# A change to a kernel

A Trainium2 kernel in raw Bass. Each change is traced through the code before it is run; then its result is given, and at the end why.

## The inputs

From the reference program:

~~~python
kernel_name = 'mk_adaln_ffn_d1_seqx_r4_30d875'
~~~

The reference program's inputs, by name, type and shape:

~~~text
x: float32 [2, 1024, 256]
cond_1024: float32 [2, 256]
L0_cond_weight: float32 [256, 256]
L0_ffn_router_w: float32 [8, 256]
L0_ffn_router_b: float32 [8]
L0_ffn_lang_w: float32 [4, 256]
L0_ffn_lang_b: float32 [4]
L0_ffn_w1: float32 [8, 256, 1024]
L0_ffn_b1: float32 [8, 1024]
L0_ffn_w2: float32 [8, 1024, 256]
L0_ffn_b2: float32 [8, 256]
~~~

## The kernel

This version passes the check below. Parts that the changes do not touch are left out, as marked.

~~~python
from contextlib import ExitStack
import concourse.bass as bass
from concourse import mybir
F32, F16, I32, U32 = mybir.dt.float32, mybir.dt.float16, mybir.dt.int32, mybir.dt.uint32
ALU, ACT, AX = mybir.AluOpType, mybir.ActivationFunctionType, mybir.AxisListType
RED = bass.bass_isa.ReduceOp
P = 128
NB, SEQ, D = 2, 1024, 256
E, L, F = 8, 4, 1024
NR = E + L
N = NB * SEQ
T = N // P
TB = T // NB
K = 2
NT = N * K // P + E - 1
KD, KF = D // P, F // P
GH = KF // 2
ROW = D + E
EPS = 1e-8
# ... lines 20 to 29 stand in the diff
C_GELU, C_H, C_O, C_P, NCUR = KF, KF + 1, KF + 2, KF + 3, KF + 4
def adaln_moe(nc, x, cond, cw, rw, rb, lw, lb, w1, b1, w2, b2, out):
    y_rows = nc.dram_tensor("y_rows", (N + P, ROW), F32, kind="Internal").ap()
    x_tiles = x.rearrange("b (t p) d -> p (b t) d", p=P)
    w1_v = w1.rearrange("e (k p) f -> e p k f", p=P)
    w2_v = w2.rearrange("e (c p) d -> e p c d", p=P)
    ctx = ExitStack()
    with ctx:
        def sb(name, shape, dt=F32):
            return ctx.enter_context(nc.sbuf_tensor(name, shape, dt))
        def sem(name):
            return ctx.enter_context(nc.semaphore(name))
        wsp = sb("wsp", [P, E, 4 * HALF], F16)
        stage = sb("stage", [P, SLOTS, HALF])
        pay = sb("pay", [P, T * ROW])
        onehot = sb("onehot", [P, K * T * P], F16)
        b2bc = sb("b2bc", [P, E, D])
        tilehot = sb("tilehot", [P, K * T, NT], F16)
        rows = sb("rows", [P, RING, ROW])
        scratch = wsp[:, E - 2, :].bitcast(F32)
        xin = wsp[:, E - 1, :].bitcast(F32).rearrange("p (t d) -> p t d", t=T)
# ... lines 51 to 55 left out
        W = carve(KD * D).rearrange("p (k d) -> p k d", k=KD)
        WT = carve(KD * D).rearrange("p (o i) -> p o i", o=KD)
# ... lines 58 to 60 left out
        ident = sb("ident", [P, P])
        tri = sb("tri", [P, P], F16)
        ones = sb("ones", [P, P], F16)
        iota = sb("iota", [P, P], I32)
        first = sb("first", [P, E], I32)
        home = sb("home", [P, E], I32)
        tok1 = sb("tok1", [P, T], I32)
        padi = sb("padi", [P, 1], I32)
        padf = sb("padf", [P, 1])
        tiles_i = sb("tiles_i", [1, NT - E, E], I32)
        te = sb("te", [1, NT], I32)
        condT = sb("condT", [P, KD, NB])
        ys = sb("ys", [P, KD, NB])
        ysq = sb("ysq", [P, KD, NB])
        RL = sb("RL", [NR, D])
        biasr = sb("biasr", [P, NR])
        R = sb("R", [P, KD, NR])
        Rd = sb("Rd", [P, NB, KD, NR])
        dv = sb("dv", [P, 5, KD * NB])
        dcol = sb("dcol", [P, KD, NB])
        b1r = sb("b1r", [E * KF, P])
        tab = sb("tab", [P, E, NCUR])
        cur = sb("cur", [P, RING, NCUR])
# ... lines 84 to 106 stand in the diff
        slot = sb("slot", [P, K, T])
        sloti = sb("sloti", [P, 3, K * T], I32)
        idx = sb("idx", [P, NT], U32)
        padv = sb("padv", [P, NT])
        warm = sb("warm", [P, 1])
# ... lines 112 to 122 left out
        eq, r2, oh = share(T, E), share(T, E), share(K, T, E)
        payv = pay[:, :].rearrange("p (t r) -> p t r", t=T)
        h32 = pay[:, 0:2 * GH * P].rearrange("p (g n) -> p g n", g=2)
        hsp = pay[:, 2 * GH * P:2 * GH * P + NH * GH * P].bitcast(F16).rearrange(
            "p (h s c n) -> p h s c n", h=NH, s=2, c=GH)
        ohv = onehot[:, :].rearrange("p (c s) -> p c s", s=P)
        xsp = onehot[:, 0:RING * 2 * D].rearrange("p (r s k n) -> p r s k n", r=RING, s=2, k=KD)
# ... lines 130 to 136 stand in the diff
        wt_psum = sem("wt_psum"); wt_ready = sem("wt_ready"); rb_psum = sem("rb_psum")
        sq_ready = sem("sq_ready"); v_psum = sem("v_psum"); v_ready = sem("v_ready"); v_root = sem("v_root")
        d_ready = sem("d_ready"); rd_ready = sem("rd_ready"); d_psum = sem("d_psum"); wr_psum = sem("wr_psum")
        wp_ready = sem("wp_ready"); b1_ready = sem("b1_ready"); b1_max = sem("b1_max")
        xt_psum = sem("xt_psum"); xt_ready = sem("xt_ready"); y_psum = sem("y_psum"); y_ready = sem("y_ready")
        y_sq = sem("y_sq"); ym_ready = sem("ym_ready"); y_max = sem("y_max")
        lang_in = sem("lang_in"); lang_exp = sem("lang_exp"); gap_in = sem("gap_in"); gap_exp = sem("gap_exp")
        picked = sem("picked"); p_ready = sem("p_ready"); ranked = sem("ranked"); hot_ready = sem("hot_ready")
        mapped = sem("mapped"); idx_ready = sem("idx_ready"); te_ready = sem("te_ready")
        w_sq = sem("w_sq"); w_max = sem("w_max"); w_scaled = sem("w_scaled"); w_hi = sem("w_hi"); w_split = sem("w_split")
        tab_ready = sem("tab_ready")
        dve_step = sem("dve_step")
# ... lines 149 to 189 stand in the diff
            g.memset(ident[:, :], 0.0).then_inc(consts, 1)
            g.memset(tri[:, :], 1.0).then_inc(consts, 1)
            g.memset(ones[:, :], 1.0).then_inc(consts, 1)
            g.iota(iota[:, :], pattern=[[1, P]], base=0, channel_multiplier=0).then_inc(consts, 1)
            g.iota(first[:, :], pattern=[[-1, E]], base=E, channel_multiplier=0).then_inc(consts, 1)
            g.iota(home[:, :], pattern=[[P, E]], base=0, channel_multiplier=0).then_inc(consts, 1)
            g.iota(tok1[:, :], pattern=[[P, T]], base=1, channel_multiplier=1).then_inc(consts, 1)
            g.iota(padi[:, :], pattern=[[0, 1]], base=N + 1, channel_multiplier=1).then_inc(consts, 1)
# ... lines 198 to 227 stand in the diff
                                     ).then_inc(gathered[j % RING], 16)
            pool.wait_ge(y_written, 16)
            pool.wait_ge(pads_out, 32)
            pool.wait_ge(idx_ready, 1)
            for j in range(RING):
# ... lines 233 to 241 stand in the diff
                g.indirect_dma_start(out=out, out_offset=bass.IndirectOffsetOnAxis(ap=idx[:, j:j + 1], axis=0),
                                     in_=outb[:, j % RING, :], in_offset=None,
                                     compute_op=ALU.add).then_inc(added, 16)
            pool.wait_ge(added, 16 * NT)
# ... lines 246 to 266 stand in the diff
                    last = mm(ps[:, 3, b * D + o * P:b * D + (o + 1) * P],
                              dcol[:, o, b:b + 1].broadcast_to([P, P]), ident[:, :], start=True, stop=True)
            last.then_inc(d_psum, 1)
            pe.wait_ge(rd_ready, 1)
            pe.wait_ge(wt_ready, 1)
            for b in range(NB):
                for k in range(KD):
                    for o in range(KD):
                        last = mm(ps[:, 4, (b * KD + k) * NR:(b * KD + k + 1) * NR], WT[:, o, k * P:(k + 1) * P],
                                  Rd[:, b, o, :], start=(o == 0), stop=(o == KD - 1))
            last.then_inc(wr_psum, 1)
            def transpose_x(t):
                if t % 4 == 0:
                    pe.wait_ge(x_in[t // 4], 16)
                if t >= 2:
                    pe.wait_ge(xt_ready, t - 1)
                for k in range(KD):
# ... lines 284 to 291 stand in the diff
                if t >= 2:
                    pe.wait_ge(y_ready, t - 1)
                for k in range(KD):
                    last = mm(ps[:, t % 2, 0:D + NR], xT[:, t % 2, k * P:(k + 1) * P], Wp[:, t // TB, k, :],
                              start=(k == 0), stop=(k == KD - 1))
                last.then_inc(y_psum, 1)
            pe.wait_ge(picked, 1)
            mm(ps[:, 2, 0:T * E], tri[:, :], M16[:, :, :].rearrange("p t e -> p (t e)"), start=True, stop=False)
            for t in range(T - 1):
                mm(ps[:, 2, (t + 1) * E:T * E].rearrange("p (a e) -> p a e", e=E), ones[:, :],
# ... lines 302 to 309 stand in the diff
                pe.wait_ge(gathered[u % RING], 16 * (i + 1 + u // RING))
                if not (isinstance(j, int) and j == 0):
                    pe.wait_ge(x_split, j)
# ... lines 313 to 383 stand in the diff
                    act.wait_ge(y_psum, t - 1)
                a.activation(xT[:, t % 2, :], ps[:, 5 + t % 2, 0:D], ACT.Copy).then_inc(xt_ready, 1)
                if t % 4 == 3:
                    c = t // 4
                    act.wait_ge(y_ready, t + 1)
# ... lines 389 to 422 stand in the diff
            steps = [0]
            def step(ins):
# ... lines 425 to 440 stand in the diff
            step(v.tensor_tensor(dv[:, 4, :], dv[:, 3, :], dv[:, 0, :], ALU.mult))
            step(v.tensor_scalar(dv[:, 3, :], dv[:, 4, :], -0.5, 1.5, ALU.mult, ALU.add))
            dve.wait_ge(v_ready, 1)
            v.tensor_tensor(dcol[:, :, :].rearrange("p o b -> p (o b)"), dv[:, 2, :], dv[:, 3, :],
                            ALU.mult).then_inc(d_ready, 1)
            dve.wait_ge(d_ready, 1)
            for b in range(NB):
                last = v.tensor_tensor(Rd[:, b, :, :], R[:, :, :], dcol[:, :, b:b + 1].broadcast_to([P, KD, NR]), ALU.mult)
            last.then_inc(rd_ready, 1)
            dve.wait_ge(d_psum, 1)
            for b in range(NB):
# ... lines 452 to 487 stand in the diff
            dve.wait_ge(y_ready, T)
            step(v.tensor_reduce(s1[:, 0, :], lang, AX.X, ALU.max))
            v.tensor_tensor(lpp[:, :, 0:L], lang, over(s1[:, 0, :], L), ALU.subtract).then_inc(lang_in, 1)
            dve.wait_ge(y_sq, 4)
            v.tensor_reduce(ysm[:, :], ysum[:, :], AX.X, ALU.max).then_inc(ym_ready, 1)
# ... lines 493 to 497 left out
            for q in range(E // L):
                last = v.scalar_tensor_tensor(out=route[:, :, q * L:(q + 1) * L], in0=le[:, :, :], scalar=0.1,
# ... lines 500 to 517 left out
            step(v.tensor_scalar(s1[:, 0, :], s1[:, 5, :], 1.0, None, ALU.add))
            step(v.reciprocal(s1[:, 1, :], s1[:, 0, :]))
            step(v.tensor_tensor(s1[:, 2, :], s1[:, 5, :], s1[:, 1, :], ALU.mult))
            step(v.tensor_tensor(eq[:, :, :], oh[:, 0, :, :], over(s1[:, 1, :], E), ALU.mult))
            step(v.tensor_tensor(r2[:, :, :], oh[:, 1, :, :], over(s1[:, 2, :], E), ALU.mult))
            v.tensor_tensor(payv[:, :, D:ROW], eq[:, :, :], r2[:, :, :], ALU.add).then_inc(p_ready, 1)
# ... lines 524 to 547 stand in the diff
            for k in range(K):
# ... lines 549 to 645 stand in the diff
        "L0_ffn_w1", "L0_ffn_b1", "L0_ffn_w2", "L0_ffn_b2"]
def kernel(**inputs):
    import numpy as _np
    import concourse.bacc as _bacc
# ... lines 650 to 661 left out
~~~

## The check

Each version is built for the chip and then run in the instruction-level simulator with its race detector on. The run must end, and the outputs must be finite and agree with the reference within bounds. A version can fail by a data race, a semaphore race, a deadlock, NaN or inf, wrong values, a read of memory that it has not written, or a refusal by the build. The simulator fills memory that was never written with NaN and refuses most reads of bytes that still belong to an earlier tile.

## Change 1, to the kernel above

~~~diff
--- before.py
+++ after.py
@@ -20,10 +20,15 @@
 HALF = KD * F
 SLOTS = 4
 RING = 3
+LAST = NT // RING - 1
+EARLY = 6
+PEELED = 2
 NH = 2 * RING
 BIG = 1e30
 FIELD_SCALE = 268 - 64
 FIELD_GELU = 27
+FIELD_MAX = 254
+ULP = float(1 << 23)
 FIELD_H = 389 - 128
 FIELD_HB = 267
 FIELD_O = 113 + 64
@@ -84,23 +89,23 @@
         wsum = sb("wsum", [P, 2 * E])
         wmax = sb("wmax", [P, 2 * E])
         wt = sb("wt", [P, 2 * E], I32)
-        wfield = sb("wfield", [P, 2 * E], I32)
         wscale = sb("wscale", [P, 2 * E])
         ysum = sb("ysum", [P, T // 4])
         ysm = sb("ysm", [P, 1])
         ymax = sb("ymax", [P, 1])
         yt = sb("yt", [P, 1], I32)
-        yfield = sb("yfield", [P, 1], I32)
         yscale = sb("yscale", [P, 1])
         bmx = sb("bmx", [P, E])
         bmax = sb("bmax", [P, E])
         bfield = sb("bfield", [P, E], I32)
-        fld = sb("fld", [P, 4, E])
-        fldi = sb("fldi", [P, 3, E], I32)
+        fld = sb("fld", [P, 2, E])
+        nfb = sb("nfb", [P, E])
+        yg = sb("yg", [P, 2])
         s1 = sb("s1", [P, 8, T])
         M16 = sb("M16", [P, T, E], F16)
         Mt = sb("Mt", [P, E], F16)
-        tl = sb("tl", [P, 6, E])
+        tl = sb("tl", [P, 4, L + E])
+        base = sb("base", [P, 3, E])
         tli = sb("tli", [P, 2, E], I32)
         cmp = sb("cmp", [1, NT - E, E])
         tef = sb("tef", [1, NT - E])
@@ -130,7 +135,7 @@
         outb = onehot[:, RING * 2 * D:RING * 4 * D].bitcast(F32).rearrange("p (r n) -> p r n", r=RING)
         ps = ctx.enter_context(nc.psum_tensor("ps", [P, 8, 512], F32))
         HB, OB, XB, MB = 0, 3, 6, 7
-        consts = sem("consts"); small_in = sem("small_in"); x_in = [sem(f"x_in{c}") for c in range(4)]
+        consts = sem("consts"); small_in = sem("small_in"); cond_in = sem("cond_in"); x_in = [sem(f"x_in{c}") for c in range(4)]
         w_in = [sem(f"w_in{i}") for i in range(SLOTS)]
         b2_in = sem("b2_in"); pads_out = sem("pads_out"); x_copied = sem("x_copied"); y_written = sem("y_written")
         zero_ready = sem("zero_ready")
@@ -149,41 +154,52 @@
         gathered = [sem(f"gathered{r}") for r in range(RING)]
         t_done = sem("t_done"); x_hi = sem("x_hi"); x_split = sem("x_split")
         l1_done = sem("l1_done"); gelu_done = sem("gelu_done"); h_hi = sem("h_hi"); h_split = sem("h_split")
-        l2_done = sem("l2_done"); o_read = sem("o_read"); o_ready = sem("o_ready"); added = sem("added")
+        l2_done = sem("l2_done"); o_sum = sem("o_sum"); o_read = sem("o_read"); o_ready = sem("o_ready"); added = sem("added")
+        def parts_of(n):
+            e = n // 2
+            if n % 2 == 0:
+                return [wsp[:, e, s * HALF:(s + 1) * HALF].rearrange("p (c d) -> p c d", d=D) for s in range(2)]
+            both = wsp[:, e, 2 * HALF:4 * HALF].rearrange("p (c s d) -> p c s d", c=KF, s=2)
+            return [both[:, :, s, :] for s in range(2)]
+        def staged(n):
+            return stage[:, n % SLOTS, :].rearrange("p (c d) -> p c d", d=D)
         def expert_of(eng, j):
+            if isinstance(j, int) and j < E:
+                return j
             return eng.value_load(te[0:1, bass.ds(j, 1)], min_val=0, max_val=E - 1)
         block = ctx.enter_context(nc.Block())
         @block.sync
         def _(sp):
-            sp.dma_start(W, cw.rearrange("(k p) d -> p k d", p=P)).then_inc(small_in, 16)
+            sp.dma_start(W, cw.rearrange("(k p) d -> p k d", p=P)).then_inc(cond_in, 16)
             for b in range(NB):
                 for k in range(KD):
                     sp.dma_start(condT[:, k, b:b + 1],
-                                 cond[b, k * P:(k + 1) * P].rearrange("(p a) -> p a", a=1)).then_inc(small_in, 16)
+                                 cond[b, k * P:(k + 1) * P].rearrange("(p a) -> p a", a=1)).then_inc(cond_in, 16)
             sp.dma_start(RL[0:E, :], rw).then_inc(small_in, 16)
             sp.dma_start(RL[E:NR, :], lw).then_inc(small_in, 16)
+            sp.dma_start(b1r[:, :], b1.rearrange("e (c p) -> (e c) p", p=P)).then_inc(small_in, 16)
             sp.dma_start(biasr[:, 0:E], rb.rearrange("(a n) -> a n", a=1).broadcast_to([P, E])).then_inc(small_in, 16)
             sp.dma_start(biasr[:, E:NR], lb.rearrange("(a n) -> a n", a=1).broadcast_to([P, L])).then_inc(small_in, 16)
-            sp.dma_start(b1r[:, :], b1.rearrange("e (c p) -> (e c) p", p=P)).then_inc(small_in, 16)
-            for c in range(4):
-                sp.dma_start(xin[:, 4 * c:4 * c + 4, :], x_tiles[:, 4 * c:4 * c + 4, :]).then_inc(x_in[c], 16)
-            for n in range(2 * E):
+            def load_weights(n):
                 if n >= SLOTS:
                     sp.wait_ge(w_split, n - SLOTS + 1)
                 src = (w1_v if n % 2 == 0 else w2_v)[n // 2]
                 dst = stage[:, n % SLOTS, :].rearrange("p (k f) -> p k f", k=KD if n % 2 == 0 else KF)
                 sp.dma_start(dst, src).then_inc(w_in[n % SLOTS], 16)
-                if n == 3:
+            for n in range(EARLY + SLOTS):
+                load_weights(n)
+                if n == 7:
                     sp.wait_ge(zero_ready, 1)
                     sp.dma_start(y_rows[N:N + P, :], rows[:, 0, :]).then_inc(pads_out, 16)
                     sp.dma_start(out[N:N + P, :], rows[:, 0, 0:D]).then_inc(pads_out, 16)
-                    sp.dma_start(out[0:N, :], x.rearrange("b s d -> (b s) d")).then_inc(x_copied, 16)
-                if n == 9:
-                    sp.wait_ge(p_ready, 1)
-                    sp.dma_start(y_rows[0:N, :].rearrange("(t p) r -> p t r", p=P), payv).then_inc(y_written, 16)
-                    sp.wait_ge(idx_ready, 1)
-                    sp.dma_start(b2bc[:, :, :].rearrange("p e d -> p (e d)"),
-                                 b2.rearrange("(a e) d -> a (e d)", a=1).broadcast_to([P, E * D])).then_inc(b2_in, 16)
+            sp.wait_ge(p_ready, 1)
+            sp.dma_start(y_rows[0:N, :].rearrange("(t p) r -> p t r", p=P), payv).then_inc(y_written, 16)
+            sp.dma_start(out[0:N, :], x.rearrange("b s d -> (b s) d")).then_inc(x_copied, 16)
+            sp.wait_ge(idx_ready, 1)
+            sp.dma_start(b2bc[:, :, :].rearrange("p e d -> p (e d)"),
+                         b2.rearrange("(a e) d -> a (e d)", a=1).broadcast_to([P, E * D])).then_inc(b2_in, 16)
+            for n in range(EARLY + SLOTS, 2 * E):
+                load_weights(n)
         @block.gpsimd
         def _(pool):
             g = nc.gpsimd
@@ -198,30 +214,32 @@
             g.iota(tiles_i[:, :, :], pattern=[[1, NT - E], [0, E]], base=0, channel_multiplier=0).then_inc(consts, 1)
             g.iota(te[:, 0:E], pattern=[[1, E]], base=0, channel_multiplier=0).then_inc(consts, 1)
             g.memset(lpp[:, :, L:L + 1], 0.0).then_inc(consts, 1)
+            g.memset(tl[:, :, 0:L], 0.0).then_inc(consts, 1)
             g.memset(rows[:, 0, :], 0.0).then_inc(zero_ready, 1)
-            pool.wait_ge(consts, 11)
+            pool.wait_ge(consts, 12)
             g.affine_select(out=ident[:, :], in_=ident[:, :], compare_op=ALU.not_equal, fill=1.0, base=0,
                             pattern=[[-1, P]], channel_multiplier=1).then_inc(consts, 1)
             g.affine_select(out=tri[:, :], in_=tri[:, :], compare_op=ALU.is_gt, fill=0.0, base=0,
                             pattern=[[1, P]], channel_multiplier=-1).then_inc(consts, 1)
             g.tensor_copy(padf[:, :], padi[:, :]).then_inc(consts, 1)
-            def split_hi(n):
-                e, o = n // 2, (n % 2) * 2 * HALF
+            def largest(n):
                 pool.wait_ge(w_sq, n + 1)
                 g.partition_all_reduce(wmax[:, n:n + 1], wsum[:, n:n + 1], P, RED.max).then_inc(w_max, 1)
-                if e == E - 2 and n % 2 == 0:
+            def split_hi(n):
+                if n + 1 < 2 * E:
+                    largest(n + 1)
+                if n == 2 * (E - 2):
                     pool.wait_ge(y_psum, T)
                 pool.wait_ge(w_scaled, n + 1)
-                g.tensor_scalar(wsp[:, e, o:o + HALF], stage[:, n % SLOTS, :], wscale[:, n:n + 1], 1.0,
+                g.tensor_scalar(parts_of(n)[0], staged(n), wscale[:, n:n + 1], 1.0,
                                 ALU.mult, ALU.mult).then_inc(w_hi, 1)
             pool.wait_ge(b1_ready, 1)
             g.partition_all_reduce(bmax[:, :], bmx[:, :], P, RED.max).then_inc(b1_max, 1)
-            for n in range(6):
+            largest(0)
+            for n in range(EARLY):
                 split_hi(n)
             pool.wait_ge(ym_ready, 1)
             g.partition_all_reduce(ymax[:, :], ysm[:, :], P, RED.max).then_inc(y_max, 1)
-            for n in range(6, 2 * E):
-                split_hi(n)
             def gather(j):
                 g.indirect_dma_start(out=rows[:, j % RING, :], out_offset=None, in_=y_rows,
                                      in_offset=bass.IndirectOffsetOnAxis(ap=idx[:, j:j + 1], axis=0)
@@ -233,9 +251,12 @@
                 gather(j)
             pool.wait_ge(x_copied, 16)
             for j in range(NT):
-                if j + RING < NT:
-                    pool.wait_ge(x_split, j + 1)
-                    gather(j + RING)
+                for n in range(EARLY + 2 * j, min(EARLY + 2 * j + 2, 2 * E)):
+                    split_hi(n)
+                for q in ([RING, RING + 1] if j == 0 else [j + RING + 1]):
+                    if q < NT:
+                        pool.wait_ge(x_split, q - RING + 1)
+                        gather(q)
                 pool.wait_ge(o_ready, j + 1)
                 if j:
                     pool.wait_ge(added, 16 * j)
@@ -246,21 +267,22 @@
         @block.tensor
         def _(pe):
             mm, tr = nc.tensor.matmul, nc.tensor.transpose
-            pe.wait_ge(consts, 14)
-            pe.wait_ge(small_in, 16 * 10)
+            pe.wait_ge(consts, 15)
+            pe.wait_ge(cond_in, 16 * 5)
             for o in range(KD):
                 for k in range(KD):
                     last = tr(ps[:, 0, (o * KD + k) * P:(o * KD + k + 1) * P], W[:, k, o * P:(o + 1) * P], ident[:, :])
             last.then_inc(wt_psum, 1)
-            for k in range(KD):
-                tr(ps[:, 1, k * NR:(k + 1) * NR], RL[:, k * P:(k + 1) * P], ident[0:NR, 0:NR])
-            tr(ps[:, 1, 64:64 + E * KF], b1r[:, :], ident[0:E * KF, 0:E * KF]).then_inc(rb_psum, 1)
             pe.wait_ge(sq_ready, 1)
             for o in range(KD):
                 for k in range(KD):
                     last = mm(ps[:, 2, o * NB:(o + 1) * NB], Wsq[:, k, o * P:(o + 1) * P], ysq[:, k, :],
                               start=(k == 0), stop=(k == KD - 1))
             last.then_inc(v_psum, 1)
+            pe.wait_ge(small_in, 16 * 5)
+            for k in range(KD):
+                tr(ps[:, 1, k * NR:(k + 1) * NR], RL[:, k * P:(k + 1) * P], ident[0:NR, 0:NR])
+            tr(ps[:, 1, 64:64 + E * KF], b1r[:, :], ident[0:E * KF, 0:E * KF]).then_inc(rb_psum, 1)
             pe.wait_ge(d_ready, 1)
             for b in range(NB):
                 for o in range(KD):
@@ -284,8 +306,9 @@
                     last = tr(ps[:, 5 + t % 2, k * P:(k + 1) * P], xin[:, t, k * P:(k + 1) * P], ident[:, :])
                 last.then_inc(xt_psum, 1)
             transpose_x(0)
-            pe.wait_ge(wp_ready, 1)
             for t in range(T):
+                if t % TB == 0:
+                    pe.wait_ge(wp_ready, t // TB + 1)
                 if t + 1 < T:
                     transpose_x(t + 1)
                 pe.wait_ge(xt_ready, t + 1)
@@ -302,8 +325,8 @@
                    M16[:, t:t + 1, :].broadcast_to([P, T - 1 - t, E]), start=False, stop=(t == T - 2))
             mm(ps[:, 3, 0:E], ones[:, :], Mt[:, :], start=True, stop=True).then_inc(ranked, 1)
             for c in range(K * T):
-                if c % T == 0:
-                    pe.wait_ge(hot_ready, c // T + 1)
+                if c == 0:
+                    pe.wait_ge(hot_ready, 1)
                 last = mm(ps[:, MB, 0:NT], ohv[:, c, :], tilehot[:, c, :], start=(c == 0), stop=(c == K * T - 1))
             last.then_inc(mapped, 1)
             def transpose_rows(j, i, u):
@@ -313,71 +336,80 @@
                 for k in range(KD):
                     last = tr(ps[:, XB, k * P:(k + 1) * P], rows[:, u % RING, k * P:(k + 1) * P], ident[:, :])
                 last.then_inc(t_done, 1)
-            def up(j, u):
-                e = expert_of(pe, j)
-                pe.wait_ge(w_split, 2 * e + 1)
-                pe.wait_ge(x_split, j + 1)
-                for gg in range(2):
-                    n = 2 * u + gg
-                    if not (isinstance(j, int) and 2 * j + gg < RING):
-                        pe.wait_ge(gelu_done, 2 * j + gg - 2)
-                    for c in range(GH):
-                        cc = gg * GH + c
-                        steps = [(w, s, k) for w, s in ((0, 0), (0, 1), (1, 0)) for k in range(KD)]
-                        for q, (w, s, k) in enumerate(steps):
-                            o = w * HALF + k * F + cc * P
-                            last = mm(ps[:, HB + n % RING, c * P:(c + 1) * P],
-                                      wsp[:, bass.ds(e, 1), o:o + P].rearrange("p a f -> p (a f)"),
-                                      xsp[:, u % RING, s, k, :], start=(q == 0), stop=(q == len(steps) - 1))
-                    last.then_inc(l1_done, 1)
-            def down(j, u):
-                e = expert_of(pe, j)
-                pe.wait_ge(w_split, 2 * e + 2)
-                if not (isinstance(j, int) and j < RING):
-                    pe.wait_ge(o_read, j - RING + 1)
-                for c in range(KF):
-                    if c % GH == 0:
-                        pe.wait_ge(h_split, 2 * j + c // GH + 1)
-                    for s, w in ((0, 0), (0, 1), (1, 0)):
-                        o = (2 + w) * HALF + c * D
-                        last = mm(ps[:, OB + u % RING, 0:D], hsp[:, (2 * u + c // GH) % NH, s, c % GH, :],
-                                  wsp[:, bass.ds(e, 1), o:o + D].rearrange("p a f -> p (a f)"),
-                                  start=(c == 0 and s == 0 and w == 0), stop=(c == KF - 1 and s == 1))
-                last.then_inc(l2_done, 1)
-            pe.wait_ge(te_ready, 1)
+            def blocks(uj, uu, ue, gg, dj, du, de, dg):
+                if uj is not None:
+                    if isinstance(uj, int) and uj < E:
+                        pe.wait_ge(w_split, 2 * uj + 1)
+                    pe.wait_ge(x_split, uj + 1)
+                    if not (isinstance(uj, int) and 2 * uj + gg < RING):
+                        pe.wait_ge(gelu_done, 2 * uj + gg - 2)
+                if dj is not None:
+                    if isinstance(dj, int) and dj < E:
+                        pe.wait_ge(w_split, 2 * dj + 2)
+                    if dg == 0 and not (isinstance(dj, int) and dj < RING):
+                        pe.wait_ge(o_read, dj - RING + 1)
+                    pe.wait_ge(h_split, 2 * dj + dg + 1)
+                up_last = down_last = None
+                for c in range(GH):
+                    if uj is not None:
+                        steps = [(0, 0, 0), (0, 0, 1), (0, 1, 0), (0, 1, 1), (1, 0, 0), (1, 1, 0)]
+                        for q, (w, k, s) in enumerate(steps):
+                            o = w * HALF + k * F + (gg * GH + c) * P
+                            up_last = mm(ps[:, HB + (2 * uu + gg) % RING, c * P:(c + 1) * P],
+                                         wsp[:, bass.ds(ue, 1), o:o + P].rearrange("p a f -> p (a f)"),
+                                         xsp[:, uu % RING, s, k, :], start=(q == 0), stop=(q == len(steps) - 1))
+                    if dj is not None:
+                        cc = dg * GH + c
+                        for s, width in ((0, 2 * D), (1, D)):
+                            o = 2 * HALF + cc * 2 * D
+                            down_last = mm(ps[:, OB + du % RING, 0:width], hsp[:, (2 * du + dg) % NH, s, c, :],
+                                           wsp[:, bass.ds(de, 1), o:o + width].rearrange("p a f -> p (a f)"),
+                                           start=(cc == 0 and s == 0), stop=(cc == KF - 1 and s == 1))
+                if uj is not None:
+                    up_last.then_inc(l1_done, 1)
+                if dj is not None and dg == 1:
+                    down_last.then_inc(l2_done, 1)
+            def turn(j, i, u, e_before, e_now, e_next, first=False, turned=True):
+                if turned:
+                    transpose_rows(j + 2, i, u + 2)
+                down = (None, 0, 0, 0) if first else (j - 1, u - 1 + RING, e_before, 1)
+                blocks(j + 1, u + 1, e_next, 0, *down)
+                blocks(j + 1, u + 1, e_next, 1, j, u, e_now, 0)
             transpose_rows(0, 0, 0)
             transpose_rows(1, 0, 1)
-            up(0, 0)
-            for u in range(RING):
-                transpose_rows(u + 2, 0, u + 2)
-                up(u + 1, u + 1)
-                down(u, u)
-            with pe.Fori(1, NT // RING - 1) as i:
+            for gg in range(2):
+                blocks(0, 0, 0, gg, None, 0, 0, 0)
+            for j in range(PEELED * RING):
+                turn(j, j // RING, j % RING, j - 1, j, j + 1, first=(j == 0))
+            pe.wait_ge(te_ready, 1)
+            pe.wait_ge(w_split, 2 * E)
+            with pe.Fori(PEELED, LAST) as i:
+                before, now = expert_of(pe, RING * i - 1), expert_of(pe, RING * i)
                 for u in range(RING):
-                    transpose_rows(RING * i + u + 2, i, u + 2)
-                    up(RING * i + u + 1, u + 1)
-                    down(RING * i + u, u)
-            i = NT // RING - 1
-            transpose_rows(NT - 1, i, 2)
-            up(NT - 2, 1)
-            down(NT - 3, 0)
-            up(NT - 1, 2)
-            down(NT - 2, 1)
-            down(NT - 1, 2)
+                    after = expert_of(pe, RING * i + u + 1)
+                    turn(RING * i + u, i, u, before, now, after)
+                    before, now = now, after
+            j = RING * LAST
+            es = [expert_of(pe, q) for q in range(j - 1, NT)]
+            turn(j, LAST, 0, es[0], es[1], es[2])
+            turn(j + 1, LAST, 1, es[1], es[2], es[3], turned=False)
+            blocks(None, 0, 0, 0, j + 1, 1, es[2], 1)
+            for dg in range(2):
+                blocks(None, 0, 0, 0, j + 2, 2, es[3], dg)
         @block.scalar
         def _(act):
             a = nc.scalar
+            for c in range(4):
+                act.dma_start(xin[:, 4 * c:4 * c + 4, :], x_tiles[:, 4 * c:4 * c + 4, :]).then_inc(x_in[c], 16)
             act.wait_ge(wt_psum, 1)
             a.activation(WT.rearrange("p o i -> p (o i)"), ps[:, 0, :], ACT.Copy).then_inc(wt_ready, 1)
             act.wait_ge(v_ready, 1)
             a.activation(dv[:, 1, :], dv[:, 0, :], ACT.Sqrt).then_inc(v_root, 1)
             def square_weights(n):
-                e, o = n // 2, (n % 2) * 2 * HALF + HALF
                 act.wait_ge(w_in[n % SLOTS], 16 * (n // SLOTS + 1))
-                if e >= E - 2:
+                if n // 2 >= E - 2:
                     act.wait_ge(y_psum, T)
-                a.activation(wsp[:, e, o:o + HALF], stage[:, n % SLOTS, :], ACT.Square,
-                             accum_out=wsum[:, n:n + 1]).then_inc(w_sq, 1)
+                a.activation(parts_of(n)[1], staged(n), ACT.Square, accum_out=wsum[:, n:n + 1]).then_inc(w_sq, 1)
             for t in range(T):
                 act.wait_ge(xt_psum, t + 1)
                 if t >= 2:
@@ -389,34 +421,35 @@
                     a.activation(ohv[:, 8 * c:8 * c + 8, :].rearrange("p (t b) s -> p t (b s)", b=2),
                                  payv[:, 4 * c:4 * c + 4, 0:D], ACT.Square,
                                  accum_out=ysum[:, c:c + 1]).then_inc(y_sq, 1)
-                if t in (2, 4, 6, 8, 10, 12):
-                    square_weights(t // 2 - 1)
+                if t % 2 == 1 and t >= 3:
+                    square_weights((t - 3) // 2)
             act.wait_ge(lang_in, 1)
             a.activation(le[:, :, :], lpp[:, :, 0:L], ACT.Exp).then_inc(lang_exp, 1)
-            for n in (6, 7):
-                square_weights(n)
             act.wait_ge(gap_in, 1)
             a.activation(s1[:, 5, :], s1[:, 4, :], ACT.Exp).then_inc(gap_exp, 1)
-            for n in range(8, 2 * E):
-                square_weights(n)
             a.activation(warm[:, :], s1[:, 4, 0:1], ACT.Gelu)
-            def gelus(j, u):
-                act.wait_ge(x_split, j + 1)
+            square_weights(7)
+            def gelus(j, u, gg):
+                n = 2 * u + gg
+                if gg == 0:
+                    act.wait_ge(x_split, j + 1)
+                act.wait_ge(l1_done, 2 * j + gg + 1)
+                if not (isinstance(j, int) and j == 0):
+                    act.wait_ge(h_split, 2 * j + gg - 1)
+                for c in range(GH):
+                    cc = gg * GH + c
+                    last = a.activation(h32[:, gg, c * P:(c + 1) * P], ps[:, HB + n % RING, c * P:(c + 1) * P],
+                                        ACT.Gelu, bias=cur[:, u, cc:cc + 1], scale=cur[:, u, C_GELU:C_GELU + 1])
+                last.then_inc(gelu_done, 1)
+            for j in range(PEELED * RING):
                 for gg in range(2):
-                    n = 2 * u + gg
-                    act.wait_ge(l1_done, 2 * j + gg + 1)
-                    if not (isinstance(j, int) and j == 0):
-                        act.wait_ge(h_split, 2 * j + gg - 1)
-                    for c in range(GH):
-                        cc = gg * GH + c
-                        last = a.activation(h32[:, gg, c * P:(c + 1) * P], ps[:, HB + n % RING, c * P:(c + 1) * P],
-                                            ACT.Gelu, bias=cur[:, u, cc:cc + 1], scale=cur[:, u, C_GELU:C_GELU + 1])
-                    last.then_inc(gelu_done, 1)
-            for u in range(RING):
-                gelus(u, u)
-            with act.Fori(1, NT // RING) as i:
+                    gelus(j, j % RING, gg)
+                    if 8 + 2 * j + gg < 2 * E:
+                        square_weights(8 + 2 * j + gg)
+            with act.Fori(PEELED, NT // RING) as i:
                 for u in range(RING):
-                    gelus(RING * i + u, u)
+                    for gg in range(2):
+                        gelus(RING * i + u, u, gg)
         @block.vector
         def _(dve):
             v = nc.vector
@@ -425,16 +458,16 @@
                 steps[0] += 1
                 ins.then_inc(dve_step, 1)
                 dve.wait_ge(dve_step, steps[0])
-            dve.wait_ge(small_in, 16 * 10)
+            dve.wait_ge(cond_in, 16 * 5)
             step(v.tensor_scalar(ys[:, :, :], condT[:, :, :], D ** -0.5, None, ALU.mult))
             step(v.tensor_tensor(ysq[:, :, :], ys[:, :, :], ys[:, :, :], ALU.mult))
             v.tensor_tensor(Wsq, W, W, ALU.mult).then_inc(sq_ready, 1)
+            dve.wait_ge(v_psum, 1)
+            v.tensor_scalar(dv[:, 0, :], ps[:, 2, 0:KD * NB], EPS, None, ALU.add).then_inc(v_ready, 1)
             dve.wait_ge(rb_psum, 1)
             step(v.tensor_copy(R[:, :, :], ps[:, 1, 0:KD * NR].rearrange("p (k n) -> p k n", k=KD)))
             step(v.tensor_copy(tab[:, :, 0:KF], ps[:, 1, 64:64 + E * KF].rearrange("p (e c) -> p e c", e=E)))
             v.tensor_reduce(bmx[:, :], tab[:, :, 0:KF], AX.X, ALU.max, apply_absolute_value=True).then_inc(b1_ready, 1)
-            dve.wait_ge(v_psum, 1)
-            v.tensor_scalar(dv[:, 0, :], ps[:, 2, 0:KD * NB], EPS, None, ALU.add).then_inc(v_ready, 1)
             dve.wait_ge(v_root, 1)
             step(v.reciprocal(dv[:, 2, :], dv[:, 1, :]))
             step(v.tensor_tensor(dv[:, 3, :], dv[:, 2, :], dv[:, 2, :], ALU.mult))
@@ -452,36 +485,32 @@
                 for k in range(KD):
                     v.scalar_tensor_tensor(out=Wp[:, b, k, 0:D], in0=W[:, k, :], scalar=ys[:, k, b:b + 1],
                                            in1=ps[:, 3, b * D:(b + 1) * D], op0=ALU.mult, op1=ALU.mult)
-            dve.wait_ge(wr_psum, 1)
-            for b in range(NB):
-                last = v.tensor_tensor(
+                if b == 0:
+                    dve.wait_ge(wr_psum, 1)
+                v.tensor_tensor(
                     Wp[:, b, :, D:D + NR],
                     ps[:, 4, b * KD * NR:(b + 1) * KD * NR].rearrange("p (k n) -> p k n", k=KD),
-                    ys[:, :, b:b + 1].broadcast_to([P, KD, NR]), ALU.mult)
-            last.then_inc(wp_ready, 1)
-            dve.wait_ge(b1_max, 1)
-            step(v.tensor_scalar(bfield[:, :], bmax[:, :].bitcast(I32), 23, None, ALU.logical_shift_right))
-            step(v.tensor_scalar(fld[:, 3, :], bfield[:, :], -1.0, float(FIELD_HB), ALU.mult, ALU.add))
+                    ys[:, :, b:b + 1].broadcast_to([P, KD, NR]), ALU.mult).then_inc(wp_ready, 1)
             def scale_weights(n):
                 dve.wait_ge(w_max, n + 1)
                 step(v.tensor_scalar(wt[:, n:n + 1], wmax[:, n:n + 1].bitcast(I32), 24, None, ALU.logical_shift_right))
-                step(v.tensor_scalar(wfield[:, n:n + 1], wt[:, n:n + 1], -1.0, float(FIELD_SCALE), ALU.mult, ALU.add))
-                v.tensor_scalar(wscale[:, n:n + 1].bitcast(I32), wfield[:, n:n + 1], 23, None,
-                                ALU.logical_shift_left).then_inc(w_scaled, 1)
+                v.tensor_scalar(wscale[:, n:n + 1].bitcast(I32), wt[:, n:n + 1], -ULP, FIELD_SCALE * ULP,
+                                ALU.mult, ALU.add).then_inc(w_scaled, 1)
             def split_lo(n):
-                e, o = n // 2, (n % 2) * 2 * HALF
+                if n + 1 < 2 * E:
+                    scale_weights(n + 1)
+                hi, lo = parts_of(n)
                 dve.wait_ge(w_hi, n + 1)
-                v.scalar_tensor_tensor(out=wsp[:, e, o + HALF:o + 2 * HALF], in0=stage[:, n % SLOTS, :],
-                                       scalar=wscale[:, n:n + 1], in1=wsp[:, e, o:o + HALF],
+                v.scalar_tensor_tensor(out=lo, in0=staged(n), scalar=wscale[:, n:n + 1], in1=hi,
                                        op0=ALU.mult, op1=ALU.subtract).then_inc(w_split, 1)
             for t in range(T):
                 dve.wait_ge(y_psum, t + 1)
                 v.tensor_tensor(lg[:, t, :], ps[:, t % 2, D:D + NR], biasr[:, :], ALU.add)
                 v.tensor_copy(payv[:, t, 0:D], ps[:, t % 2, 0:D]).then_inc(y_ready, 1)
-                if t in (4, 6, 8, 10, 12, 14):
-                    scale_weights(t // 2 - 2)
-                if t in (5, 7, 9, 11, 13, 15):
-                    split_lo((t - 1) // 2 - 2)
+                if t == 3:
+                    scale_weights(0)
+                if t % 2 == 1 and t >= 5:
+                    split_lo((t - 5) // 2)
             lang, route = lg[:, :, E:NR], lg[:, :, 0:E]
             def over(ap, n):
                 return ap.rearrange("p (t a) -> p t a", a=1).broadcast_to([P, T, n])
@@ -524,24 +553,18 @@
             dve.wait_ge(ranked, 1)
             step(v.tensor_scalar(tli[:, 0, :], ps[:, 3, 0:E], float(P - 1), None, ALU.add))
             step(v.tensor_scalar(tli[:, 1, :], tli[:, 0, :], 7, None, ALU.logical_shift_right))
-            step(v.tensor_scalar(tl[:, 0, :], tli[:, 1, :], -1.0, 0.0, ALU.add, ALU.max))
-            src = 0
-            for d in (1, 2, 4):
-                step(v.tensor_copy(tl[:, src + 1, 0:d], tl[:, src, 0:d]))
-                step(v.tensor_tensor(tl[:, src + 1, d:E], tl[:, src, d:E], tl[:, src, 0:E - d], ALU.add))
-                src += 1
-            step(v.tensor_tensor(cmp[:, :, :], tiles_i[:, :, :],
-                                 tl[0:1, src:src + 1, :].broadcast_to([1, NT - E, E]), ALU.is_ge))
-            step(v.tensor_reduce(tef[:, :], cmp[:, :, :], AX.X, ALU.add))
-            v.tensor_scalar(te[:, E:NT], tef[:, :], float(E - 1), None, ALU.min).then_inc(te_ready, 1)
-            step(v.tensor_tensor(tl[:, 4, :], tl[:, src, :], tl[:, 0, :], ALU.subtract))
-            step(v.tensor_scalar(tl[:, 5, :], tl[:, 4, :], float(P), float((E - 1) * P), ALU.mult, ALU.add))
-            step(v.tensor_tensor(tl[:, 1, :], tl[:, 5, :], home[:, :], ALU.subtract))
+            step(v.tensor_scalar(tl[:, 0, L:], tli[:, 1, :], -1.0, 0.0, ALU.add, ALU.max))
+            for q, d in enumerate((1, 2, 4)):
+                step(v.tensor_tensor(tl[:, q + 1, L:], tl[:, q, L:], tl[:, q, L - d:L + E - d], ALU.add))
+            ends = tl[:, 3, L:]
+            step(v.tensor_tensor(base[:, 0, :], ends, tl[:, 0, L:], ALU.subtract))
+            step(v.tensor_scalar(base[:, 1, :], base[:, 0, :], float(P), float((E - 1) * P), ALU.mult, ALU.add))
+            step(v.tensor_tensor(base[:, 2, :], base[:, 1, :], home[:, :], ALU.subtract))
             rank = ps[:, 2, 0:T * E].rearrange("p (t e) -> p t e", e=E)
             def each(ap):
                 return ap.rearrange("p (a e) -> p a e", a=1).broadcast_to([P, T, E])
             dve.wait_ge(p_ready, 1)
-            step(v.scalar_tensor_tensor(out=eq[:, :, :], in0=rank, scalar=float(P), in1=each(tl[:, 1, :]),
+            step(v.scalar_tensor_tensor(out=eq[:, :, :], in0=rank, scalar=float(P), in1=each(base[:, 2, :]),
                                         op0=ALU.is_ge, op1=ALU.mult))
             step(v.tensor_tensor(r2[:, :, :], rank, eq[:, :, :], ALU.add))
             step(v.tensor_tensor(eq[:, :, :], r2[:, :, :], each(home[:, :]), ALU.add))
@@ -549,97 +572,118 @@
                 step(v.tensor_tensor(r2[:, :, :], oh[:, k, :, :], eq[:, :, :], ALU.mult))
                 step(v.tensor_reduce(slot[:, k, :], r2[:, :, :], AX.X, ALU.add))
             step(v.tensor_copy(sloti[:, 0, :], slot[:, :, :].rearrange("p k t -> p (k t)")))
-            v.tensor_scalar(sloti[:, 1, :], sloti[:, 0, :], 7, None, ALU.logical_shift_right)
+            dve.wait_ge(y_max, 1)
             step(v.tensor_scalar(sloti[:, 2, :], sloti[:, 0, :], P - 1, None, ALU.bitwise_and))
-            dve.wait_ge(y_max, 1)
+            step(v.tensor_scalar(sloti[:, 1, :], sloti[:, 0, :], 7, None, ALU.logical_shift_right))
             for k in range(K):
-                def wide(ap, n):
-                    return ap.rearrange("p (t a) -> p t a", a=1).broadcast_to([P, T, n])
+                c = slice(k * T, (k + 1) * T)
+                v.tensor_tensor(ohv[:, c, :], iota[:, :].rearrange("p (a n) -> p a n", a=1).broadcast_to([P, T, P]),
+                                over(sloti[:, 2, c], P), ALU.is_equal)
+            for k in range(K):
                 c = slice(k * T, (k + 1) * T)
                 step(v.tensor_tensor(tilehot[:, c, :],
                                      iota[:, 0:NT].rearrange("p (a n) -> p a n", a=1).broadcast_to([P, T, NT]),
-                                     wide(sloti[:, 1, c], NT), ALU.is_equal))
-                v.tensor_tensor(tilehot[:, c, :], tilehot[:, c, :], wide(tok1[:, :], NT), ALU.mult)
-                v.tensor_tensor(ohv[:, c, :], iota[:, :].rearrange("p (a n) -> p a n", a=1).broadcast_to([P, T, P]),
-                                wide(sloti[:, 2, c], P), ALU.is_equal).then_inc(hot_ready, 1)
+                                     over(sloti[:, 1, c], NT), ALU.is_equal))
+            for k in range(K):
+                c = slice(k * T, (k + 1) * T)
+                last = v.tensor_tensor(tilehot[:, c, :], tilehot[:, c, :], over(tok1[:, :], NT), ALU.mult)
+            last.then_inc(hot_ready, 1)
+            step(v.tensor_scalar(yt[:, :], ymax[:, :].bitcast(I32), 24, None, ALU.logical_shift_right))
+            v.tensor_scalar(yscale[:, :].bitcast(I32), yt[:, :], -ULP, FIELD_SCALE * ULP, ALU.mult, ALU.add)
+            v.tensor_scalar(yg[:, 0:1], yt[:, :], -float(FIELD_GELU), None, ALU.add)
+            v.tensor_scalar(yg[:, 1:2], yt[:, :], -1.0, float(FIELD_H), ALU.mult, ALU.add)
+            dve.wait_ge(b1_max, 1)
+            step(v.tensor_scalar(bfield[:, :], bmax[:, :].bitcast(I32), 23, None, ALU.logical_shift_right))
+            step(v.tensor_scalar(nfb[:, :], bfield[:, :], -float(FIELD_HB), -float(FIELD_MAX), ALU.add, ALU.max))
+            wt2 = wt[:, :].rearrange("p (e w) -> p e w", w=2)
+            def tables(e0, e1):
+                dve.wait_ge(w_scaled, 2 * e1)
+                t1, t2 = wt2[:, e0:e1, 0], wt2[:, e0:e1, 1]
+                v.tensor_scalar(tab[:, e0:e1, C_GELU].bitcast(I32), t1, yg[:, 0:1], ULP, ALU.add, ALU.mult)
+                step(v.scalar_tensor_tensor(out=fld[:, 0, e0:e1], in0=t1, scalar=yg[:, 1:2], in1=nfb[:, e0:e1],
+                                            op0=ALU.subtract, op1=ALU.max))
+                v.tensor_scalar(tab[:, e0:e1, C_H].bitcast(I32), fld[:, 0, e0:e1], -ULP, None, ALU.mult)
+                step(v.scalar_tensor_tensor(out=fld[:, 1, e0:e1], in0=t2, scalar=float(FIELD_O), in1=fld[:, 0, e0:e1],
+                                            op0=ALU.add, op1=ALU.add))
+                step(v.tensor_scalar(tab[:, e0:e1, C_O].bitcast(I32), fld[:, 1, e0:e1], 1.0, ULP, ALU.max, ALU.mult))
+            tables(0, EARLY // 2)
             dve.wait_ge(mapped, 1)
             step(v.tensor_scalar(padv[:, :], ps[:, MB, 0:NT], 0.0, padf[:, 0:1], ALU.is_equal, ALU.mult))
             v.scalar_tensor_tensor(out=idx[:, :], in0=ps[:, MB, 0:NT], scalar=-1.0, in1=padv[:, :],
                                    op0=ALU.add, op1=ALU.add).then_inc(idx_ready, 1)
-            for n in range(6, 2 * E):
-                scale_weights(n)
-                split_lo(n)
-            step(v.tensor_scalar(yt[:, :], ymax[:, :].bitcast(I32), 24, None, ALU.logical_shift_right))
-            step(v.tensor_scalar(yfield[:, :], yt[:, :], -1.0, float(FIELD_SCALE), ALU.mult, ALU.add))
-            step(v.tensor_scalar(yscale[:, :].bitcast(I32), yfield[:, :], 23, None, ALU.logical_shift_left))
-            wt2 = wt[:, :].rearrange("p (e w) -> p e w", w=2)
-            ytb = yt[:, :].broadcast_to([P, E])
-            step(v.tensor_tensor(fld[:, 0, :], wt2[:, :, 0], ytb, ALU.add))
-            step(v.tensor_scalar(fld[:, 1, :], fld[:, 0, :], -1.0, float(FIELD_H), ALU.mult, ALU.add))
-            step(v.tensor_tensor(fld[:, 1, :], fld[:, 1, :], fld[:, 3, :], ALU.min))
-            step(v.tensor_scalar(fld[:, 1, :], fld[:, 1, :], 1.0, 254.0, ALU.max, ALU.min))
-            step(v.tensor_tensor(fld[:, 2, :], wt2[:, :, 1], fld[:, 1, :], ALU.subtract))
-            step(v.tensor_scalar(fld[:, 2, :], fld[:, 2, :], float(FIELD_O), None, ALU.add))
-            step(v.tensor_scalar(fld[:, 0, :], fld[:, 0, :], -float(FIELD_GELU), None, ALU.add))
-            step(v.tensor_scalar(fldi[:, :, :], fld[:, 0:3, :], 1.0, 254.0, ALU.max, ALU.min))
-            for q, c in ((0, C_GELU), (1, C_H), (2, C_O)):
-                last = v.tensor_scalar(tab[:, :, c].bitcast(I32), fldi[:, q, :], 23, None, ALU.logical_shift_left)
-            step(last)
+            step(v.tensor_tensor(cmp[:, :, :], tiles_i[:, :, :],
+                                 tl[0:1, 3:4, L:].broadcast_to([1, NT - E, E]), ALU.is_ge))
+            step(v.tensor_reduce(tef[:, :], cmp[:, :, :], AX.X, ALU.add))
+            v.tensor_scalar(te[:, E:NT], tef[:, :], float(E - 1), None, ALU.min).then_inc(te_ready, 1)
             def split_x(j, u):
                 e = expert_of(dve, j)
                 r = u % RING
                 dve.wait_ge(t_done, j + 1)
+                v.tensor_scalar(xsp[:, r, 0, :, :].rearrange("p k n -> p (k n)"), ps[:, XB, 0:D], yscale[:, 0:1], None,
+                                ALU.mult).then_inc(x_hi, 1)
                 if not (isinstance(j, int) and j < RING):
                     dve.wait_ge(o_ready, j - RING + 1)
                 v.tensor_copy(cur[:, r, 0:C_P], tab[:, bass.ds(e, 1), 0:C_P].rearrange("p a c -> p (a c)"))
                 v.tensor_copy(cur[:, r, C_P:NCUR], rows[:, r, bass.ds(e + D, 1)])
-                v.tensor_scalar(xsp[:, r, 0, :, :].rearrange("p k n -> p (k n)"), ps[:, XB, 0:D], yscale[:, 0:1], None,
-                                ALU.mult).then_inc(x_hi, 1)
                 dve.wait_ge(x_hi, j + 1)
                 v.scalar_tensor_tensor(out=xsp[:, r, 1, :, :].rearrange("p k n -> p (k n)"), in0=ps[:, XB, 0:D],
                                        scalar=yscale[:, 0:1], in1=xsp[:, r, 0, :, :].rearrange("p k n -> p (k n)"),
                                        op0=ALU.mult, op1=ALU.subtract).then_inc(x_split, 1)
-            def split_h(j, u):
-                for gg in range(2):
-                    n = (2 * u + gg) % NH
-                    hi, lo = (hsp[:, n, s, :, :].rearrange("p c n -> p (c n)") for s in range(2))
-                    s_h = cur[:, u % RING, C_H:C_H + 1]
-                    if gg == 0:
-                        dve.wait_ge(x_split, j + 1)
-                    dve.wait_ge(gelu_done, 2 * j + gg + 1)
-                    v.tensor_scalar(hi, h32[:, gg, :], s_h, None, ALU.mult).then_inc(h_hi, 1)
-                    dve.wait_ge(h_hi, 2 * j + gg + 1)
-                    v.scalar_tensor_tensor(out=lo, in0=h32[:, gg, :], scalar=s_h, in1=hi,
-                                           op0=ALU.mult, op1=ALU.subtract).then_inc(h_split, 1)
+            def split_h(j, u, gg):
+                n = (2 * u + gg) % NH
+                hi, lo = (hsp[:, n, s, :, :].rearrange("p c n -> p (c n)") for s in range(2))
+                s_h = cur[:, u % RING, C_H:C_H + 1]
+                if gg == 0:
+                    dve.wait_ge(x_split, j + 1)
+                dve.wait_ge(gelu_done, 2 * j + gg + 1)
+                v.tensor_scalar(hi, h32[:, gg, :], s_h, None, ALU.mult).then_inc(h_hi, 1)
+                dve.wait_ge(h_hi, 2 * j + gg + 1)
+                v.scalar_tensor_tensor(out=lo, in0=h32[:, gg, :], scalar=s_h, in1=hi,
+                                       op0=ALU.mult, op1=ALU.subtract).then_inc(h_split, 1)
             def rows_out(j, u):
                 e = expert_of(dve, j)
                 r = u % RING
+                s_o = cur[:, r, C_O:C_O + 1]
                 dve.wait_ge(l2_done, j + 1)
                 if not (isinstance(j, int) and j < RING):
                     dve.wait_ge(added, 16 * (j - RING + 1))
-                v.scalar_tensor_tensor(out=outb[:, r, :], in0=ps[:, OB + r, 0:D], scalar=cur[:, r, C_O:C_O + 1],
+                v.scalar_tensor_tensor(out=outb[:, r, :], in0=ps[:, OB + r, 0:D], scalar=s_o,
                                        in1=b2bc[:, bass.ds(e, 1), :].rearrange("p a d -> p (a d)"),
+                                       op0=ALU.mult, op1=ALU.add).then_inc(o_sum, 1)
+                dve.wait_ge(o_sum, j + 1)
+                v.scalar_tensor_tensor(out=outb[:, r, :], in0=ps[:, OB + r, D:2 * D], scalar=s_o, in1=outb[:, r, :],
                                        op0=ALU.mult, op1=ALU.add).then_inc(o_read, 1)
                 dve.wait_ge(o_read, j + 1)
                 v.tensor_scalar(outb[:, r, :], outb[:, r, :], cur[:, r, C_P:NCUR], None, ALU.mult).then_inc(o_ready, 1)
+            def turn(j, u, first=False, turned=True, split=()):
+                split = list(split)
+                split_h(j, u, 1)
+                for n in split[:1]:
+                    split_lo(n)
+                if not first:
+                    rows_out(j - 1, u - 1 + RING)
+                if turned:
+                    split_x(j + 2, u + 2)
+                split_h(j + 1, u + 1, 0)
+                for n in split[1:]:
+                    split_lo(n)
+                if split:
+                    tables(split[0] // 2, split[0] // 2 + 1)
             dve.wait_ge(y_written, 16)
             dve.wait_ge(b2_in, 16)
+            dve.wait_ge(te_ready, 1)
             split_x(0, 0)
             split_x(1, 1)
-            split_h(0, 0)
-            for u in range(RING):
-                split_x(u + 2, u + 2)
-                split_h(u + 1, u + 1)
-                rows_out(u, u)
-            with dve.Fori(1, NT // RING - 1) as i:
+            split_h(0, 0, 0)
+            for j in range(PEELED * RING):
+                turn(j, j % RING, first=(j == 0),
+                     split=range(EARLY + 2 * j, min(EARLY + 2 * j + 2, 2 * E)))
+            with dve.Fori(PEELED, LAST) as i:
                 for u in range(RING):
-                    split_x(RING * i + u + 2, u + 2)
-                    split_h(RING * i + u + 1, u + 1)
-                    rows_out(RING * i + u, u)
-            split_x(NT - 1, 2)
-            split_h(NT - 2, 1)
-            rows_out(NT - 3, 0)
-            split_h(NT - 1, 2)
+                    turn(RING * i + u, u)
+            turn(NT - 3, 0)
+            turn(NT - 2, 1, turned=False)
+            split_h(NT - 1, 2, 1)
             rows_out(NT - 2, 1)
             rows_out(NT - 1, 2)
 _INS = ["x", "cond_1024", "L0_cond_weight", "L0_ffn_router_w", "L0_ffn_router_b", "L0_ffn_lang_w", "L0_ffn_lang_b",
~~~

### Trace

1. Hunks in diff order.
 - Constants: `LAST` = 39//3 - 1 = 12, `EARLY` = 6, `PEELED` = 2, `FIELD_MAX`, `ULP`. NT = 2048*2//128 + 7 = 39.
 - Small tensors: `wfield`, `yfield`, `fldi` go; `nfb`, `yg`, `base` come; `fld` and `tl` are reshaped.
 - Semaphores `cond_in`, `o_sum`; helpers `parts_of`, `staged`; `expert_of` returns j for an int j < E.
 - Sync: `cond_in`/`small_in` split, new load order, x load moved to the scalar queue.
 - Pool: `tl` memset, `largest` split from `split_hi`, weight splits n = 6..15 moved into the tile loop, gathers one tile further ahead.
 - Tensor: wait counts, order of transposes, `wp_ready` per batch, one `hot_ready`, interleaved up/down `blocks`, down matmuls 512 wide.
 - Scalar: squares spread over the x loop and the peeled gelus.
 - Vector: shorter prefix sum, field arithmetic by ULP, `tables`, new `turn` with splits, two-part `rows_out`.

2. Start-up counts. `cond_in` gets 1 + NB*KD = 5 transfers, and the waits are 80. `small_in` gets RL twice, b1r and biasr twice: 5, wait 80. Vector reads `biasr` after `y_psum`, and the PE has passed `small_in` by then. `consts`: 12 from memsets and iotas, 3 more after `pool.wait_ge(consts, 12)`, and the PE waits 15. Closed.

3. `wp_ready` per batch. Is Wp of batch 1 written while the PE reads batch 0? Those are different slices; t = 8 waits 2. PSUM: Vector still reads banks 3 and 4 while the PE writes 0, 1, 5 and 6. Bank 1 held R and b1r, copied out by Vector before `d_ready`. Closed.

4. Prefix sum: `tl` columns 0:L are zeroed on Pool and ordered through `consts` 15, the PE and `v_psum`. For d = 4 the read is `tl[:, 2, 0:8]`, inside the row. Row 3 holds the ends, and `te` reads `tl[0:1, 3:4, L:]`. Closed.

5. Field arithmetic. `wt * -ULP + 204*ULP` is an integer times 2^23, exact in fp32 and below 2^31 for a field of at most 254. C_H is `-fld0`, that is min(261 - t1 - yt, 267 - bfield, 254), the old formula without its lower clamp. C_O is t2 + 177 + fld0, the old one again. Closed.

6. Down layout. `both` is 8*2*256 = 4096 columns, which is 2*HALF. A width of 512 fp32 is one 2 KiB bank, the limit that the Trainium skill's PSUM page gives. The start covers all 512 columns, and the s = 1 matmul adds to 0:256 only. Is a stop missing on 256:512? That page says the last flag behaves as 0x0, so nothing on the chip depends on it. `rows_out` adds both halves, with `o_sum` between; `o_read` now follows the second PSUM read. Closed.

7. PSUM ring. Up half m waits `gelu_done` ≥ m-2, so half m-3 (same bank, m%3) has been read. Down banks 3..5 wait `o_read` dj-2. Closed.

8. Early weight pipeline. ACT squares 0..6 at t = 3, 5, ..., 15. Pool runs `largest(0)`, then `split_hi(0..5)`, each beginning with `largest(n + 1)`, so `w_max` reaches 7. Vector does `scale_weights(0)` at t = 3 and `split_lo(0..5)` at t = 5..15, each beginning with `scale_weights(n + 1)`, up to n = 6, which waits `w_max` 7. Load 9 waits `w_split` 6. At t = 15 ACT waits `y_ready` 16, which Vector increments before its `split_lo(5)`. No cycle here.

9. The tile loop, Pool iteration 0. `for n in range(EARLY + 2 * j, min(EARLY + 2 * j + 2, 2 * E))` gives n = 6, 7. `split_hi(6)` runs `largest(7)`: `w_sq` 8 comes from `square_weights(7)` after the warm Gelu. `split_hi(7)` runs `largest(8)`: `w_sq` 9 comes after `gelus(0, 0, 0)`. `w_max` is now 9 (indices 0..8). Then gathers 3 and 4, waiting `x_split` 1 and 2. Then `pool.wait_ge(o_ready, j + 1)`, value 1.

10. Vector up to there. `split_x(0)`, `split_x(1)`, `split_h(0, 0, 0)`. `turn(0)` with first=True and split 6, 7: `split_h(0,0,1)`; `split_lo(6)`, which runs `scale_weights(7)` (`w_max` 8, reached) and waits `w_hi` 7, reached; `split_x(2)`; `split_h(1,1,0)`; `split_lo(7)`, which runs `scale_weights(8)` (`w_max` 9, reached) and waits `w_hi` 8, reached; `tables(3, 4)` waits `w_scaled` 8. No `rows_out`, so `o_ready` is still 0 at the end of turn 0.

11. Vector `turn(1)`, split 8, 9. The order in the code is `split_h(j, u, 1)`, then `for n in split[:1]: split_lo(n)`, then `rows_out(j - 1, ...)`. The first split is `split_lo(8)`. It begins with `scale_weights(9)`, whose first line is `dve.wait_ge(w_max, n + 1)`, value 10. Who raises `w_max` to 10? Only `largest(9)`, called from `split_hi(8)`, which stands in Pool iteration 1.

12. Does Pool reach iteration 1? It must pass `pool.wait_ge(o_ready, 1)` at the end of iteration 0. `o_ready` is incremented only by the last line of `rows_out`. The first call is `rows_out(0, ...)` in `turn(1)`, after `split_lo(8)` on the same Vector queue. So Vector waits `w_max` 10 from Pool while Pool waits `o_ready` 1 from Vector.

13. Can another path break the ring? `largest` is called once before the early loop and otherwise only inside `split_hi`. The loop body of Pool stands whole between diff and listing, and a wait on a queue holds what follows it. Were `w_max` already 10, `split_lo(8)` would still wait `w_hi` 9, also from `split_hi(8)`. No timing changes this: the ring is fixed by program order.

14. Remaining places, briefly. cur slot r is rewritten at `split_x(j)` after `o_ready` j-2. xsp hi is now written before that wait, yet `t_done` j+1 follows up(j-1) on the PE, so up(j-3) is done. `rows` slot q%3 waits `x_split` q-2. `tables` for expert j+3 ends turn j, before `split_x(j+3)` in turn j+1. `b2bc` still waits `idx_ready`; the `share` and `carve` bodies are left out. No other fault was found.

15. Weighing. Steps 11 and 12 give a circular wait, certain on every schedule, at the second tile. No data or value fault was found before it: the first two tiles' reads are ordered and the operands follow forms already in use. Forecast: the run stops with Vector on `w_max` 10, Pool on `o_ready` 1, and PE, ACT and Sync waiting behind them.

Verdict before the run: it deadlocks (chance of passing: 3 in 100).

### Result

The version deadlocked.

~~~text
DeadlockException: Deadlock detected!
simulate(): machine quiescent with 19 timeline(s) still parked — deadlock:
  core 0 I-180: parked on SemWait { wait: SyncWait { sync_type: semaphore, id: 168, ant_name: Some("o_ready"), wait_mode: sem_ge_imm, wait_value: Some(1), wait_reg: None }, receive_overhead_ns: 8 }
  core 0 I-3226: parked on SemWait { wait: SyncWait { sync_type: semaphore, id: 107, ant_name: Some("w_in0"), wait_mode: sem_ge_imm, wait_value: Some(64), wait_reg: None }, receive_overhead_ns: 4 }
  core 0 I-3680: parked on SemWait { wait: SyncWait { sync_type: semaphore, id: 149, ant_name: Some("w_max"), wait_mode: sem_ge_imm, wait_value: Some(10), wait_reg: None }, receive_overhead_ns: 7 }
  core 0 I-91: parked on SemWait { wait: SyncWait { sync_type: semaphore, id: 152, ant_name: Some("w_split"), wait_mode: sem_ge_imm, wait_value: Some(9), wait_reg: None }, receive_overhead_ns: 0 }
[cut]
~~~

## Trying a fix

Steps 11 and 12 found it: `w_max` 10 is Vector's wait in `split_lo(8)`, `o_ready` 1 is Pool's. `w_split` 9 (load 12) and `w_in0` 64 (`square_weights(12)`) follow; the message is cut. The repair must run `rows_out(j - 1)` before that turn's first split, in every peeled turn.

~~~diff
--- before.py
+++ after.py
@@ -659,8 +659,8 @@
                 split = list(split)
                 split_h(j, u, 1)
+                if not first:
+                    rows_out(j - 1, u - 1 + RING)
                 for n in split[:1]:
                     split_lo(n)
-                if not first:
-                    rows_out(j - 1, u - 1 + RING)
                 if turned:
                     split_x(j + 2, u + 2)
~~~

In turn j, `rows_out(j - 1)` now raises `o_ready` to j, so Pool enters iteration j and runs `split_hi(6 + 2 * j)` before Vector waits on it. Its operands are ready: `l2_done` j needs no split of turn j, and `square_weights(8 + 2 * j)` needs only load 8 + 2j, freed in turn j - 1. Counts and buffers stay the same. What remains is a race or value fault in the later tiles, which the deadlock hid. Chance of passing: 85 in 100.

The patched version passed the check.

The run confirms that the ring is gone; it was not made on a chip. The patch cures the fault, but a turn's first `split_lo` now stands behind `rows_out(j - 1)` and its wait for `l2_done` on Vector's queue. "must run" is too strong: Pool could split n = 8 ahead of its `o_ready` wait. "in every peeled turn" is too wide: only turns 1 to 4 hold both a split and a `rows_out`. "before Vector waits on it" is not assured. "needs only load 8 + 2j" omits `y_psum` and ACT's queue order.

## Why change 1 failed

Each wait of the ring stands on its own queue ahead of the increment that the other one needs; that rule comes from the code. Before the change, Pool ran every `split_hi` ahead of its tile loop, so no weight split stood behind a wait for `o_ready`. A chip would hang too; the Trainium skill's page on debugging hangs names unsatisfiable waits as a cause (not run).

The trace in hindsight. The forecast was right, and steps 11 and 12 decided it.

Step 14 is false in "`t_done` j+1 follows up(j-1) on the PE": `turn` calls `transpose_rows(j + 2, ...)` before `blocks(j + 1, ...)`, so `t_done` j+1 follows up(j-2). Up(j-3) is still finished, so its closing holds.

Step 5 is false in "the old one again": the old C_O was clamped between 1 and 254, the new one has only `ALU.max` with 1.

The patched version keeps the layout and the field arithmetic and passes, so those doubts raise no failure in the check. Step 14 left `share` and `carve` open as left-out lines.

To carry over. When work on one engine is moved into a loop that waits each trip on another engine, list for each trip which of this engine's increments the other queue needs before it can signal, counting look-ahead calls such as `scale_weights(n + 1)`, and check that they stand ahead of that wait.
